# Causal attention with rotary embedding, normalisation and gated feed-forward layer

A Trainium2 kernel in raw Bass, and a series of changes to it. Each change is traced through the code, then its result is given.

The kernel builds one list with `make_plan`, and every engine walks it in the same order: projections, rotation, score units, products with `vs`, then output projection, normalisation and a gated feed-forward per chunk. Score units rotate over three PSUM tensors in `slots`, while most side work shares the `side` bank. Counting semaphores such as `product_ready`, `act_emptied` and `dve_emptied` order each matmul against the engine that empties its bank. Late in the plan a flag is computed, and each engine reads it through `flag_of`. If it is 0, all engines but GpSimd, which supplies the mask `causal` and `rstd`, run `careful`, which recomputes 16 heads for each of 16 tiles of 128 rows with a row maximum, normalises the tiles and rewrites `out`.

## The inputs

The reference program's inputs, by name, type and shape:

~~~text
L0_attn_x: float32 [2, 1024, 128]
L0_attn_qkv: float32 [384, 128]
L0_attn_wo: float32 [128, 128]
L0_ffn_w_gate: int32 [384, 128]
L0_ffn_w_up: int32 [384, 128]
L0_ffn_w_down: int32 [128, 384]
~~~

## The kernel

This version passes the check below. Parts that the changes do not touch are left out, as marked.

~~~python
from contextlib import ExitStack
import concourse.bass as bass
from concourse import mybir
F32 = mybir.dt.float32
BF16 = mybir.dt.bfloat16
I32 = mybir.dt.int32
ALU = mybir.AluOpType
ACT = mybir.ActivationFunctionType
AX_X, AX_XYZ = mybir.AxisListType.X, mybir.AxisListType.XYZ
P = 128
B, S, D = 2, 1024, 128
HEADS, DH = 16, 8
HID = 384
NHC = HID // P
C = 512
CT = C // P
HALVES = S // C
NCH = B * HALVES
NT = S // P
SCORE_SCALE = float(DH) ** -0.5
DEQUANT = 1.0 / 127.0
EPS = 1e-5
WINDOW, V_LIMIT = 1e20, 1e12
RING = 3
NP = 8
LAG = 4
SETS, GROUPS = 2, 2
SH = HEADS // SETS
TERMS = 9
ROWS = TERMS * DH
def group_units(half):
    units = []
    first = half * CT
    for i in range(first):
        for jp in range(2):
            units.append(([(jp, jl, i, 0, C, 0) for jl in range(2)], None, [i] if jp else []))
    for jp in range(2):
        units.append(([(jp, jl, first, 0, C, 0) for jl in range(2)], "first", [first] if jp else []))
    for jp in range(2):
        pieces = []
        for jl in range(2):
            pieces += [(jp, jl, first + 1, 0, 3 * P, P), (jp, jl, first + 3, 3 * P, P, 3 * P)]
        units.append((pieces, "outer", [first + 1, first + 3] if jp else []))
    units.append(([(jp, jl, first + 2, 2 * P * jp, 2 * P, 2 * P) for jp in range(2) for jl in range(2)],
                  "inner", [first + 2]))
    return units
def make_plan():
    def attend(b, half):
        units = group_units(half)
        return [("score", b, half, st, g, n, n == len(units) - 1 and g == 1)
                for st in range(SETS) for g in range(GROUPS) for n in range(len(units))]
    def prepare(c, at=0, step=1):
        items = [(at, ("xT", c)), (at + 1, ("q", c)), (at + 3, ("k", c)), (at + 5, ("v", c))]
        if c:
            items += [(at + 2 + step * i, ("rotate", c, i // 8, i % 8)) for i in range(16)]
        return items
    def finish(e, at):
        kinds = [("oT", e, 0), ("oT", e, 1), ("onT", e), ("proj", e), ("stats", e, 0), ("scale", e, 0), ("x1T", e),
                 ("gate", e, 0), ("up", e, 0), ("gate", e, 1), ("up", e, 1), ("gate", e, 2), ("up", e, 2),
                 ("down", e), ("stats", e, 1), ("scale", e, 1)]
        return list(zip(at, kinds))
    def weave(units, *extras):
        extra = sorted((x for xs in extras for x in xs), key=lambda x: x[0])
        out = []
        for i, u in enumerate(units):
            while extra and extra[0][0] <= i:
                out.append(extra.pop(0)[1])
            out.append(u)
        return out + [it for _, it in extra]
    plan = [("weights",)] + [it for _, it in prepare(0)[:4]] + [("load", 0), ("load", 1)]
    plan += weave(attend(0, 0), prepare(1, 1, 0.8))
    plan += weave(attend(0, 1), prepare(2, 0, 1.0), prepare(3, 18, 1.0),
                  [(25, ("ffnw", 0)), (26, ("ffnw", 1)), (27, ("ffnw", 2))],
                  finish(0, [28, 29, 30, 31, 32, 34, 36, 37, 38, 39, 41, 42, 44, 47, 48, 50]))
    plan += weave(attend(1, 1), finish(1, [7, 9, 11, 13, 14, 16, 19, 21, 23, 25, 27, 29, 31, 35, 36, 39]))
    plan += weave(attend(1, 0), finish(3, [6, 7, 8, 9, 10, 11, 12, 13, 14, 15, 16, 17, 18, 19.1, 19.2, 19.3]))
    out, due, seen, block = [], [], 0, 0
    total = sum(it[0] == "score" for it in plan)
    loads = []
    order = [(0, 0), (0, 1), (1, 1), (1, 0)]
    def split_for(k):
        b, half = order[k // 2]
        return all(("rotate", b * HALVES + h, 1, 7) in out for h in range(half + 1) if b or h)
    for it in plan:
        out.append(it)
        while loads and split_for(loads[0]):
            out.append(("load", loads.pop(0)))
        if it[0] != "score":
            continue
        due.append((seen + LAG, ("pv", seen)))
        if it[6]:
            if block + 2 < 2 * NCH:
                loads.append(block + 2)
            due.append((seen + LAG + 1, ("outputs", block)))
            block += 1
        while due and (due[0][0] <= seen or seen == total - 1):
            out.append(due.pop(0)[1])
        seen += 1
    last = [it for _, it in finish(2, [0] * 16)]
    return out + last[:3] + [("flag", None)] + last[3:]
def build(nc, x, qkv, wo, w_gate, w_up, w_down, cos_t, sin_t, out, stacks):
    plan = make_plan()
    tail = [it for it in plan if it[0] == "proj"][-1][1]
    slotted = [it for it in plan if it[0] in ("weights", "xT", "q", "k", "v", "ffnw", "score", "oT", "onT", "proj", "x1T",
                                              "flag", "gate", "up", "down")]
    side_items = [it for it in slotted if it[0] != "score" and not (it[0] in ("xT", "q", "k") and it[1] == 0)
                  and not (it[0] in ("oT", "onT", "proj", "x1T", "gate", "up", "down") and it[1] == tail)]
    scores = [it for it in plan if it[0] == "score"]
    units = {half: group_units(half) for half in range(HALVES)}
    blocks = []
    for it in scores:
        if it[1:4] not in blocks:
            blocks.append(it[1:4])
    finishing = [it[1] for it in plan if it[0] == "proj"]
    qk_items = [it for it in plan if it[0] in ("q", "k")]
    by_act = [it for it in slotted if it[0] in ("xT", "v", "ffnw", "onT", "x1T", "gate")
              or (it[0] == "up" and it[1] != tail)
              or (it[0] in ("q", "k") and it[1] > 0)]
    by_dve = [it for it in slotted if it[0] in ("weights", "oT", "proj", "down", "flag")]
    diagonal = [it for it in scores if units[it[2]][it[5]][1]]
    with ExitStack() as ctx:
        def sb(name, shape, dt=F32):
            return ctx.enter_context(nc.sbuf_tensor(name, shape, dt))
        def sem(name):
            return ctx.enter_context(nc.semaphore(name))
        slots = [ctx.enter_context(nc.psum_tensor(f"slot{i}", [P, 2, C], F32)) for i in range(RING)]
        o_acc = ctx.enter_context(nc.psum_tensor("o_acc", [P, C], F32))
        side = ctx.enter_context(nc.psum_tensor("side", [P, C], F32))
        ident = sb("ident", [P, P])
        x_sb = sb("x_sb", [P, B * NT, P])
        xT = sb("xT", [P, 2, C])
        w_qkv = sb("w_qkv", [P, 3, P])
        w_o = sb("w_o", [P, P])
        w_ffn_i = sb("w_ffn_i", [P, 3, HID], I32)
# ... lines 135 to 144 left out
        qs = sb("qs", [ROWS, 2, SH, C], BF16)
        ks = sb("ks", [ROWS, SETS, HALVES, SH, C], BF16)
        vs = sb("vs", [P, B * NT, SETS * 4, GROUPS, 32])
        p_sb = sb("p_sb", [P, NP, 2, C])
        o_sb = sb("o_sb", [P, SETS, C])
# ... lines 150 to 152 left out
        y = sb("y", [P, 2, CT, P])
        x1T = sb("x1T", [P, C])
        st6 = sb("st6", [P, CT, 6])
        mv = sb("mv", [P, CT, 2])
# ... lines 157 to 210 left out
        block = ctx.enter_context(nc.Block())
        def number(items, it):
            return items.index(it) + 1
        def home(it):
            if it[0] == "score":
                return slots[scores.index(it) % RING]
            if it in side_items:
                return side
            if it[1] == tail and it[0] not in ("xT", "q", "k"):
                bank, half = {"oT": (0, it[-1]), "onT": (1, 0), "proj": (1, 1), "x1T": (2, 1), "gate": (it[-1], 0),
                              "up": (it[-1], 1), "down": (0, 0)}[it[0]]
                return slots[bank][:, half]
            return {"q": slots[0][:, 0], "k": slots[0][:, 1], "xT": slots[1][:, 0]}[it[0]]
# ... lines 224 to 231 left out
        def flag_of(eng):
            eng.wait_ge(dve_emptied, number(by_dve, ("flag", None)))
            return eng.value_load(flag[0:1, 0:1], min_val=0, max_val=1)
        def careful(eng, head_work, tile_work):
            with eng.Fori(0, B) as b:
                with eng.Fori(0, HALVES) as half:
                    with eng.Fori(0, CT) as t:
                        tiles = b * NT + half * CT + t
                        with eng.Fori(0, HEADS // 2) as pair:
                            with eng.Fori(0, 2) as g:
                                head_work(b, half, t, pair, g, tiles * HEADS + pair * 2 + g)
                        if tile_work is not None:
                            tile_work(tiles)
        def last_product(k):
            return number(slotted, [i for i in scores if i[1:4] == blocks[k]][-1])
        def wait_product(eng, it):
            eng.wait_ge(product_ready, number(slotted, it))
        def wait_emptied(eng, it):
            if it[0] == "score":
                eng.wait_ge(zeros_masked, number(scores, it))
            elif it in by_act:
                eng.wait_ge(act_emptied, number(by_act, it))
            else:
                eng.wait_ge(dve_emptied, number(by_dve, it))
        chunk_rows = x.rearrange("b (c t p) d -> (b c) p t d", c=HALVES, p=P)
        out_rows = out.rearrange("b (c t p) d -> (b c) p t d", c=HALVES, p=P)
        def key_halves(k):
            b, half, st = blocks[k]
            had = {h for bb, h, ss in blocks[:k] if (bb, ss) == (b, st)}
            return [h for h in range(half + 1) if not had or h > max(had)]
        @block.sync
        def _(sp):
            sp.dma_start(w_qkv[:], qkv.rearrange("(t p) d -> p t d", p=P)).then_inc(w_qkv_loaded, 16)
            sp.dma_start(cos_sb[:], cos_t).then_inc(rope_loaded, 16)
            sp.dma_start(sin_sb[:], sin_t).then_inc(rope_loaded, 16)
            sp.dma_start(x_sb[:, CT:2 * CT, :], chunk_rows[1]).then_inc(x_loaded[1], 16)
            sp.dma_start(w_o[:], wo).then_inc(w_o_loaded, 16)
            for c in range(2, NCH):
                sp.dma_start(x_sb[:, c * CT:(c + 1) * CT, :], chunk_rows[c]).then_inc(x_loaded[c], 16)
            for n, w in enumerate((w_gate, w_up)):
                sp.dma_start(w_ffn_i[:, n, :].rearrange("p (t d) -> p t d", t=NHC),
                             w.rearrange("(t p) d -> p t d", p=P)).then_inc(w_ffn_loaded, 16)
            sp.dma_start(w_ffn_i[:, 2, :], w_down).then_inc(w_ffn_loaded, 16)
            for it in plan:
                if it[0] in ("q", "k") and it[1] == 0 or it[0] == "rotate" and it[3] == 7:
                    c = it[1]
                    n = it[2] if it[0] == "rotate" else "qk".index(it[0])
                    for part in range(3):
                        sp.wait_ge(part_ready, 3 * (2 * c + n) + part + 1)
                        sp.dma_start(stacks[c, n, part], parts[:, n, part]).then_inc(stack_written[c], 16)
                if it[0] == "load":
                    k = it[1]
                    b, half, st = blocks[k]
                    if k >= 2:
                        sp.wait_ge(product_ready, last_product(k - 2))
                    mine = slice(st * SH * C, (st + 1) * SH * C)
                    for h in key_halves(k):
                        c = b * HALVES + h
                        sp.wait_ge(stack_written[c], 6 * 16)
                        src = stacks[c, 1].rearrange("t (d h) s -> (t d) (h s)", d=DH)[:, mine]
                        sp.dma_start(ks[:, st, h].rearrange("p h s -> p (h s)"),
                                     src.unsqueeze(0).to_broadcast([3, 3 * DH, SH * C])).then_inc(stacks_loaded[k], 16)
                    c = b * HALVES + half
                    for part in range(3):
                        src = stacks[c, 0, part].rearrange("(d h) s -> d (h s)", d=DH)[:, mine]
                        sp.dma_start(qs[3 * DH * part:3 * DH * (part + 1), k % 2].rearrange("p h s -> p (h s)"),
                                     src.unsqueeze(0).to_broadcast([3, DH, SH * C])).then_inc(stacks_loaded[k], 16)
                if it[0] == "scale" and it[2] == 1:
                    e = finishing.index(it[1])
                    sp.wait_ge(rows_normalised, 2 * e + 2)
                    sp.dma_start(out_rows[it[1]], y[:, e % 2]).then_inc(out_written[e % 2], 16)
            ok = flag_of(sp)
            for i in range(2):
                sp.wait_ge(out_written[i], 16 * NCH // 2)
            def fetch(b, half, t, pair, g, n):
                sp.wait_ge(head_done, n + 1)
                rows_of = lambda c, i: stacks[c, i].rearrange("t (d h) s -> t d h s", d=DH)
                for h in range(HALVES):
                    src = stacks[bass.ds(b * HALVES + h, 1), 1].rearrange("o t (d h) s -> h (o t d) s", d=DH)
                    src = src[bass.ds(pair * 2 + g, 1)].to_broadcast([3, 3 * DH, C])
                    sp.dma_start(ks[:, 0, 0, h], src).then_inc(stacks_fetched, 16)
                for part in range(3):
                    src = stacks[bass.ds(b * HALVES + half, 1), 0, part].rearrange("o (d h) s -> h (o d) s", d=DH)
                    src = src[bass.ds(pair * 2 + g, 1), :, bass.ds(t * P, P)].to_broadcast([3, DH, P])
                    sp.dma_start(qs[3 * DH * part:3 * DH * (part + 1), 0, 0, 0:P], src).then_inc(stacks_fetched, 16)
            def send(tiles):
                sp.wait_ge(tile_rows, 5 * tiles + 5)
                sp.dma_start(out.rearrange("b s d -> (b s) d")[bass.ds(tiles * P, P)], row).then_inc(tile_written, 16)
            with sp.If(ok == 0):
                careful(sp, fetch, send)
                sp.wait_ge(tile_written, 16 + 16 * B * NT)
        def rotate_step(eng, nce, link, c, n, src, step):
            cs = slice(c % HALVES * C, (c % HALVES + 1) * C)
            if step == 0:
                if n == 1 or c:
                    eng.wait_ge(part_ready, 3 * (2 * c + n))
                link(nce.tensor_tensor(rot[:, 0], src[:], cos_sb[:, cs], ALU.mult))
            elif step in (1, 2):
                lo, hi = ((0, 64), (64, 0))[step - 1]
                link(nce.tensor_tensor(rot[lo:lo + 64, 1], src[hi:hi + 64], sin_sb[hi:hi + 64, cs], ALU.mult))
            elif step == 3:
                link(nce.tensor_tensor(qk[:, n], rot[:, 0], rot[:, 1], ALU.add))
            elif step == 4:
                if c > 0:
                    eng.wait_ge(stack_written[c - 1], 6 * 16)
                nce.tensor_copy(parts[:, n, 0], qk[:, n]).then_inc(part_ready, 1)
            elif step == 5:
                eng.wait_ge(part_ready, 3 * (2 * c + n) + 1)
                link(nce.tensor_tensor(rot[:, 0], qk[:, n], parts[:, n, 0], ALU.subtract))
            elif step == 6:
                nce.tensor_copy(parts[:, n, 1], rot[:, 0]).then_inc(part_ready, 1)
            else:
                eng.wait_ge(part_ready, 3 * (2 * c + n) + 2)
                nce.tensor_tensor(parts[:, n, 2], rot[:, 0], parts[:, n, 1], ALU.subtract).then_inc(part_ready, 1)
        @block.gpsimd
        def _(pool):
            chain = [0]
            def link(ins):
                chain[0] += 1
                ins.then_inc(pool_chain, 1)
                pool.wait_ge(pool_chain, chain[0])
# ... lines 353 to 358 left out
            last.then_inc(vs_preset, 1)
            link(nc.gpsimd.memset(vs[:, CT:B * NT], 0.0))
            for g in range(GROUPS):
                last = nc.gpsimd.memset(vs[:, CT:B * NT, :, g, 16 + 8 * g:24 + 8 * g], 1.0)
            last.then_inc(vs_preset, 1)
            link(nc.gpsimd.memset(minus_half[:], -0.5))
            pool.wait_ge(w_ffn_loaded, 48)
            nc.gpsimd.tensor_scalar(w_ffn, w_ffn_i[:], DEQUANT, None, ALU.mult).then_inc(ffn_dequantised, 1)
            done = {"masks": 0, "rstd": 0, "hidden": 0}
            for it in plan:
                kind = it[0]
                if kind == "rotate":
                    _, c, n, step = it
                    if step == 0:
                        pool.wait_ge(act_emptied, number(by_act, ("qk"[n], c)))
                    if step in (1, 2):
                        pool.wait_ge(causal_masked, done["masks"])
                        if done["rstd"]:
                            pool.wait_ge(rstd_ready, done["rstd"])
                        if done["hidden"]:
                            pool.wait_ge(hidden_ready, done["hidden"])
                    rotate_step(pool, nc.gpsimd, link, c, n, raw[:, n], step)
                elif kind == "score" and it in diagonal:
                    u = scores.index(it)
# ... lines 383 to 403 left out
                elif kind == "up" and it[1] != tail:
# ... lines 405 to 407 left out
                    if e:
                        pool.wait_ge(product_ready, number(slotted, ("down", finishing[e - 1])))
                    nc.gpsimd.tensor_tensor(hT[:, hc], gu[:, m, 1], eg[:, m], ALU.mult).then_inc(hidden_ready, 1)
                    done["hidden"] += 1
            with pool.If(flag_of(pool) == 0):
# ... lines 413 to 418 left out
                with pool.Fori(0, B * NT) as tiles:
                    for half in range(2):
                        pool.wait_ge(tile_rows, 5 * tiles + (1, 4)[half])
                        nc.gpsimd.tensor_tensor(rstd[:, 0:1], ve[:, 0:1], minus_half[:, 0:1],
                                                ALU.pow).then_inc(tile_rstd, 1)
        @block.scalar
        def _(act):
            act.dma_start(x_sb[:, 0:CT, :], chunk_rows[0]).then_inc(x_loaded[0], 16)
            for it in plan:
# ... lines 428 to 456 left out
                elif kind == "outputs":
# ... lines 458 to 460 left out
                    if k >= 2:
                        wait_product(act, ("oT", finishing[k // 2 - 1], k % 2))
                    nc.scalar.activation(o_sb[:, k % 2], o_acc[:], ACT.Copy).then_inc(o_copied, 1)
                elif kind == "onT":
                    e = finishing.index(it[1])
                    if e:
                        wait_product(act, ("proj", finishing[e - 1]))
                    nc.scalar.activation(o_n[:], home(it)[:], ACT.Copy).then_inc(act_emptied, 1)
                elif kind == "x1T":
                    e = finishing.index(it[1])
                    if e:
                        wait_product(act, ("up", finishing[e - 1], 2))
                    nc.scalar.activation(x1T[:], home(it)[:], ACT.Copy).then_inc(act_emptied, 1)
                elif kind == "gate":
                    n = 3 * finishing.index(it[1]) + it[2]
# ... lines 476 to 484 left out
            def head(b, half, t, pair, g, n):
                act.wait_ge(maximum_ready, n + 1)
                nc.scalar.activation(probs, masked, ACT.Exp, bias=shift, scale=SCORE_SCALE).then_inc(exponentiated, 1)
                act.wait_ge(transposed, n + 1)
                nc.scalar.activation(probsT, slots[1][:].rearrange("p a c -> p (a c)"),
                                     ACT.Copy).then_inc(keys_first, 1)
            def tile(tiles):
                act.wait_ge(tile_products, 5 * tiles + 1)
                nc.scalar.activation(attnT, side[:, 0:P], ACT.Copy).then_inc(tile_copies, 1)
                act.wait_ge(tile_products, 5 * tiles + 3)
                nc.scalar.activation(row_T, side[:, 0:P], ACT.Copy).then_inc(tile_copies, 1)
                act.wait_ge(tile_products, 5 * tiles + 4)
                nc.scalar.activation(row_eg, slots[0][:, 0, 0:HID], ACT.Tanh, scale=0.5).then_inc(tile_copies, 1)
            with act.If(flag_of(act) == 0):
                careful(act, head, tile)
        @block.vector
        def _(dve):
            chain = [0]
            def link(ins):
                chain[0] += 1
                ins.then_inc(dve_chain, 1)
                dve.wait_ge(dve_chain, chain[0])
            link(nc.vector.memset(in_range[:], 1.0))
            for it in plan:
# ... lines 509 to 536 left out
                elif kind == "oT":
# ... lines 538 to 545 left out
                    if e:
                        wait_product(dve, ("onT", finishing[e - 1]))
                    for g in range(GROUPS):
                        last = nc.vector.tensor_tensor(
# ... lines 550 to 576 left out
                elif kind == "stats":
                    e, which = finishing.index(it[1]), it[2]
                    dve.wait_ge(dve_emptied, number(by_dve, (("proj", "down")[which], it[1])))
                    if 2 * e + which:
                        dve.wait_ge(rows_normalised, 2 * e + which)
# ... lines 582 to 588 left out
                elif kind == "scale":
                    e, which = finishing.index(it[1]), it[2]
                    dve.wait_ge(rstd_ready, 2 * e + which + 1)
                    for t in range(CT):
                        last = nc.vector.tensor_scalar(y[:, e % 2, t], y[:, e % 2, t], mv[:, t, 0:1], rstd[:, t:t + 1],
                                                       ALU.subtract, ALU.mult)
                    last.then_inc(rows_normalised, 1)
                elif kind == "up" and it[1] == tail:
                    n = 3 * finishing.index(it[1]) + it[2]
                    dve.wait_ge(act_emptied, number(by_act, ("gate", *it[1:])))
                    link(nc.vector.tensor_scalar(eg[:, n % 2], eg[:, n % 2], 1.0, 0.5, ALU.add, ALU.mult))
                    link(nc.vector.tensor_tensor(eg[:, n % 2], home(("gate", *it[1:]))[:], eg[:, n % 2], ALU.mult))
                    wait_product(dve, it)
                    nc.vector.tensor_tensor(hT[:, it[2]], home(it)[:], eg[:, n % 2], ALU.mult).then_inc(hidden_ready, 1)
            def head(b, half, t, pair, g, n):
                dve.wait_ge(scored, n + 1)
                s = slots[0][:].rearrange("p a c -> p (a c)")
                done = (NT - 1) * P - half * C - t * P
                nc.vector.scalar_tensor_tensor(out=keep, in0=s, scalar=0.0, in1=causal[:, bass.ds(done, S)],
                                               op0=ALU.not_equal, op1=ALU.mult)
# ... lines 609 to 617 left out
                nc.vector.tensor_copy(v_head, vs[:].rearrange("p t j g r -> p t j (g r)")
                                      [:, bass.ds(b * NT, NT), bass.ds(pair, 1), bass.ds(g * (32 + DH), DH)]
                                      .rearrange("p t o d -> p t (o d)"))
                dve.wait_ge(exponentiated, n + 1)
                nc.vector.tensor_tensor(probs, probs, keep, ALU.mult)
                dve.drain()
                nc.vector.tensor_reduce(den, probs, AX_X, ALU.add)
                dve.drain()
                nc.vector.reciprocal(inv, den).then_inc(probs_ready, 1)
                dve.wait_ge(summed, n + 1)
                nc.vector.tensor_scalar(attn_rows[:, bass.ds(pair * (2 * DH) + g * DH, DH)], o_acc[:, 0:DH], inv, None,
                                        ALU.mult).then_inc(head_done, 1)
            def norm_stats():
                dve.drain()
                nc.vector.bn_stats(st6[:, 0], row)
                dve.drain()
                nc.vector.bn_aggr(mv[:, 0], st6[:, 0])
                dve.drain()
                nc.vector.tensor_scalar(ve[:, 0:1], mv[:, 0, 1:2], EPS, None, ALU.add).then_inc(tile_rows, 1)
            def norm_scale():
                nc.vector.tensor_scalar(row, row, mv[:, 0, 0:1], rstd[:, 0:1], ALU.subtract,
                                        ALU.mult).then_inc(tile_rows, 1)
            def tile(tiles):
                dve.wait_ge(tile_written, 16 * tiles + 16)
                dve.wait_ge(tile_products, 5 * tiles + 2)
                nc.vector.tensor_tensor(row, side[:, P:2 * P],
                                        x_sb[:, bass.ds(tiles, 1)].rearrange("p o d -> p (o d)"), ALU.add)
                norm_stats()
                dve.wait_ge(tile_rstd, 2 * tiles + 1)
                norm_scale()
                dve.wait_ge(tile_copies, 3 * tiles + 3)
                nc.vector.tensor_scalar(row_eg, row_eg, 1.0, 0.5, ALU.add, ALU.mult)
                dve.drain()
                nc.vector.tensor_tensor(row_eg, slots[0][:, 0, 0:HID], row_eg, ALU.mult)
                dve.drain()
                nc.vector.tensor_tensor(row_h, slots[1][:, 0, 0:HID], row_eg, ALU.mult).then_inc(tile_rows, 1)
                dve.wait_ge(tile_products, 5 * tiles + 5)
                nc.vector.tensor_tensor(row, side[:, 0:P], row, ALU.add)
                norm_stats()
                dve.wait_ge(tile_rstd, 2 * tiles + 2)
                norm_scale()
            with dve.If(flag_of(dve) == 0):
                dve.wait_ge(mask_ready, 2)
                nc.vector.memset(attnT, 0.0).then_inc(tile_written, 16)
                nc.vector.memset(attn_rows, 0.0).then_inc(head_done, 1)
                careful(dve, head, tile)
        @block.tensor
        def _(pe):
            def mm(o, lhsT, rhs, start=True, stop=True, **kw):
                return nc.tensor.matmul(o, lhsT, rhs, start=start, stop=stop, **kw)
            for it in plan:
                kind = it[0]
                if it in side_items[1:]:
                    wait_emptied(pe, side_items[side_items.index(it) - 1])
                if kind == "weights":
                    pe.wait_ge(ident_ready, 1)
                    pe.wait_ge(w_qkv_loaded, 16)
                    for n in range(3):
                        nc.tensor.transpose(side[:, n * P:(n + 1) * P], w_qkv[:, n], ident[:])
                    pe.wait_ge(w_o_loaded, 16)
                    last = nc.tensor.transpose(side[:, 3 * P:4 * P], w_o[:], ident[:])
                elif kind == "xT":
                    c = it[1]
# ... lines 681 to 708 left out
                elif kind == "pv":
# ... lines 710 to 712 left out
                    pieces, diag, done = units[half][n]
                    if not done:
                        continue
                    if diag:
                        pe.wait_ge(causal_masked, number(diagonal, scores[u]))
                    else:
                        pe.wait_ge(zeros_masked, u + 1)
                    if g == 0 and done[0] == 0:
                        pe.wait_ge(act_emptied, number(by_act, ("v", b * HALVES + half)))
                        if k:
                            pe.wait_ge(o_copied, k)
                    held = [(u + m, piece) for m in range(-1 if diag != "inner" else 0, 1)
                            for piece in units[half][n + m][0]]
                    for tile in done:
                        for v, (jp, jl, i, col, width, first) in held:
# ... lines 728 to 730 left out
                            last = mm(o_acc[32 * j:32 * j + 32, first:first + width],
                                      vs[:, b * NT + i, 4 * st + j, g, :],
                                      p_sb[:, v % NP, jl, col:col + width],
                                      start=(g == 0 and i == 0), stop=(block_ends and jp == 1 and jl == 1),
                                      skip_group_check=True)
                    last.then_inc(pv_done, 1 if diag == "inner" else 2)
                elif kind == "oT":
                    e, st = finishing.index(it[1]), it[2]
                    pe.wait_ge(o_copied, 2 * e + st + 1)
                    for t in range(CT):
                        last = nc.tensor.transpose(home(it)[:, t * P:(t + 1) * P], o_sb[:, st, t * P:(t + 1) * P],
                                                   ident[:])
                elif kind == "onT":
                    wait_emptied(pe, ("oT", it[1], 1))
                    for t in range(CT):
                        last = nc.tensor.transpose(home(it)[:, t * P:(t + 1) * P],
                                                   o_rows[:, t].rearrange("p a r -> p (a r)"), ident[:])
                elif kind == "proj":
                    wait_emptied(pe, ("onT", it[1]))
                    for t in range(CT):
                        last = mm(home(it)[:, t * P:(t + 1) * P], o_n[:, t * P:(t + 1) * P], woT[:])
                elif kind == "x1T":
                    e = finishing.index(it[1])
                    pe.wait_ge(rows_normalised, 2 * e + 1)
                    for t in range(CT):
                        last = nc.tensor.transpose(home(it)[:, t * P:(t + 1) * P], y[:, e % 2, t], ident[:])
                elif kind == "flag":
                    pe.wait_ge(fast_ok_ready, 1)
                    last = mm(side[0:1, 0:P], fast_ok[:, 2:3], ident[:])
                elif kind in ("gate", "up"):
                    wait_emptied(pe, ("x1T", it[1]))
                    last = mm(home(it)[:], ffT[:, ("gate", "up").index(kind), it[2] * P:(it[2] + 1) * P], x1T[:])
                elif kind == "down":
                    e = finishing.index(it[1])
                    pe.wait_ge(hidden_ready, 3 * e + 3)
                    for t in range(CT):
                        for hc in range(NHC):
                            last = mm(home(it)[:, t * P:(t + 1) * P], hT[:, hc, t * P:(t + 1) * P],
                                      ffT[:, 2, hc * P:(hc + 1) * P], start=(hc == 0), stop=(hc == NHC - 1))
                if it in slotted:
                    last.then_inc(product_ready, 1)
            def head(b, half, t, pair, g, n):
                pe.wait_ge(stacks_fetched, 80 * n + 80)
                for h in range(HALVES):
                    last = mm(slots[0][:, h], qs[:, 0, 0, 0:P], ks[:, 0, 0, h])
                last.then_inc(scored, 1)
                pe.wait_ge(probs_ready, n + 1)
                for i in range(NT):
                    last = nc.tensor.transpose(slots[1][:, i // CT, (i % CT) * P:(i % CT + 1) * P],
                                               probs[:, i * P:(i + 1) * P], ident[:])
                last.then_inc(transposed, 1)
                pe.wait_ge(keys_first, n + 1)
                for i in range(NT):
                    last = mm(o_acc[:, 0:DH], probsT[:, i * P:(i + 1) * P], v_head[:, i], start=i == 0, stop=i == NT - 1)
                last.then_inc(summed, 1)
            def tile(tiles):
                pe.wait_ge(head_done, HEADS * tiles + HEADS + 1)
                nc.tensor.transpose(side[:, 0:P], attn_rows, ident[:]).then_inc(tile_products, 1)
                pe.wait_ge(tile_copies, 3 * tiles + 1)
                mm(side[:, P:2 * P], attnT, woT[:]).then_inc(tile_products, 1)
                pe.wait_ge(tile_rows, 5 * tiles + 2)
                nc.tensor.transpose(side[:, 0:P], row, ident[:]).then_inc(tile_products, 1)
                pe.wait_ge(tile_copies, 3 * tiles + 2)
                for n in range(2):
                    for hc in range(NHC):
                        cs = slice(hc * P, (hc + 1) * P)
                        last = mm(slots[n][:, 0, cs], ffT[:, n, cs], row_T)
                last.then_inc(tile_products, 1)
                pe.wait_ge(tile_rows, 5 * tiles + 3)
                for hc in range(NHC):
                    cs = slice(hc * P, (hc + 1) * P)
                    last = mm(side[:, 0:P], row_h[:, cs], ffT[:, 2, cs], start=hc == 0, stop=hc == NHC - 1)
                last.then_inc(tile_products, 1)
            with pe.If(flag_of(pe) == 0):
                careful(pe, head, tile)
_INS = ["L0_attn_x", "L0_attn_qkv", "L0_attn_wo", "L0_ffn_w_gate", "L0_ffn_w_up", "L0_ffn_w_down"]
def rope_tables():
    import numpy as np
    inv = (1.0 / np.float32(10000.0) ** (np.arange(0, DH, 2, dtype=np.float32) / np.float32(DH))).astype(np.float32)
    ang = np.arange(S, dtype=np.float32)[:, None] * inv[None, :]
    d = np.arange(P) // HEADS
    cos = np.cos(ang).astype(np.float32).T[d % (DH // 2)]
    sin = np.sin(ang).astype(np.float32).T[d % (DH // 2)]
    sin = np.where((d < DH // 2)[:, None], sin, -sin).astype(np.float32)
    return np.ascontiguousarray(cos), np.ascontiguousarray(sin)
def kernel(**inputs):
    import numpy as _np
# ... lines 818 to 823 left out
    for name, a in [(n, inputs[n]) for n in _INS] + [("cos", cos), ("sin", sin)]:
        a = _np.ascontiguousarray(a)
        arrays[f"in_{name}_dram"] = a
        args.append(nc.dram_tensor(f"in_{name}_dram", a.shape, _mybir.dt.from_np(a.dtype), kind="ExternalInput").ap())
    args.append(nc.dram_tensor("out_0_dram", (B, S, D), F32, kind="ExternalOutput").ap())
    args.append(nc.dram_tensor("stacks_dram", (NCH, 2, 3, P, C), BF16, kind="Internal").ap())
    build(nc, *args)
    r = _run(nc, [arrays], core_ids=[0])
    return r.results[0]["out_0_dram"]
~~~

## The check

Each version is built for the chip and then run in the instruction-level simulator with its race detector on. The run must end, and the outputs must be finite and agree with the reference within bounds. A version can fail by a data race (a PSUM bank conflict among them), a semaphore race, a deadlock, NaN or inf, wrong values, a read of memory that it has not written, or a refusal by the build. The simulator fills memory that was never written with NaN and refuses most reads of bytes that still belong to an earlier tile.

## Change 1, to the kernel above

~~~diff
--- before.py
+++ after.py
@@ -20,7 +20,7 @@
 SCORE_SCALE = float(DH) ** -0.5
 DEQUANT = 1.0 / 127.0
 EPS = 1e-5
-WINDOW, V_LIMIT = 1e20, 1e12
+WINDOW, V_LIMIT = 2.0, 1e12
 RING = 3
 NP = 8
 LAG = 4
@@ -78,12 +78,11 @@
     total = sum(it[0] == "score" for it in plan)
     loads = []
     order = [(0, 0), (0, 1), (1, 1), (1, 0)]
-    def split_for(k):
-        b, half = order[k // 2]
-        return all(("rotate", b * HALVES + h, 1, 7) in out for h in range(half + 1) if b or h)
     for it in plan:
         out.append(it)
-        while loads and split_for(loads[0]):
+        while loads and any(("rotate", order[loads[0] // 2][0] * HALVES + h, 1, 7) in plan
+                            and ("rotate", order[loads[0] // 2][0] * HALVES + h, 1, 7) not in out
+                            for h in range(order[loads[0] // 2][1] + 1)) is False:
             out.append(("load", loads.pop(0)))
         if it[0] != "score":
             continue
@@ -100,11 +99,11 @@
     return out + last[:3] + [("flag", None)] + last[3:]
 def build(nc, x, qkv, wo, w_gate, w_up, w_down, cos_t, sin_t, out, stacks):
     plan = make_plan()
-    tail = [it for it in plan if it[0] == "proj"][-1][1]
+    finishing_last = [it for it in plan if it[0] == "proj"][-1][1]
     slotted = [it for it in plan if it[0] in ("weights", "xT", "q", "k", "v", "ffnw", "score", "oT", "onT", "proj", "x1T",
                                               "flag", "gate", "up", "down")]
     side_items = [it for it in slotted if it[0] != "score" and not (it[0] in ("xT", "q", "k") and it[1] == 0)
-                  and not (it[0] in ("oT", "onT", "proj", "x1T", "gate", "up", "down") and it[1] == tail)]
+                  and not (it[0] in ("oT", "onT", "proj", "x1T", "gate", "up", "down") and it[1] == finishing_last)]
     scores = [it for it in plan if it[0] == "score"]
     units = {half: group_units(half) for half in range(HALVES)}
     blocks = []
@@ -113,6 +112,7 @@
             blocks.append(it[1:4])
     finishing = [it[1] for it in plan if it[0] == "proj"]
     qk_items = [it for it in plan if it[0] in ("q", "k")]
+    tail = finishing[-1]
     by_act = [it for it in slotted if it[0] in ("xT", "v", "ffnw", "onT", "x1T", "gate")
               or (it[0] == "up" and it[1] != tail)
               or (it[0] in ("q", "k") and it[1] > 0)]
@@ -317,9 +317,9 @@
             def send(tiles):
                 sp.wait_ge(tile_rows, 5 * tiles + 5)
                 sp.dma_start(out.rearrange("b s d -> (b s) d")[bass.ds(tiles * P, P)], row).then_inc(tile_written, 16)
+                sp.wait_ge(tile_written, 16 * tiles + 16)
             with sp.If(ok == 0):
                 careful(sp, fetch, send)
-                sp.wait_ge(tile_written, 16 + 16 * B * NT)
         def rotate_step(eng, nce, link, c, n, src, step):
             cs = slice(c % HALVES * C, (c % HALVES + 1) * C)
             if step == 0:
@@ -638,7 +638,6 @@
                 nc.vector.tensor_scalar(row, row, mv[:, 0, 0:1], rstd[:, 0:1], ALU.subtract,
                                         ALU.mult).then_inc(tile_rows, 1)
             def tile(tiles):
-                dve.wait_ge(tile_written, 16 * tiles + 16)
                 dve.wait_ge(tile_products, 5 * tiles + 2)
                 nc.vector.tensor_tensor(row, side[:, P:2 * P],
                                         x_sb[:, bass.ds(tiles, 1)].rearrange("p o d -> p (o d)"), ALU.add)
@@ -658,7 +657,6 @@
                 norm_scale()
             with dve.If(flag_of(dve) == 0):
                 dve.wait_ge(mask_ready, 2)
-                nc.vector.memset(attnT, 0.0).then_inc(tile_written, 16)
                 nc.vector.memset(attn_rows, 0.0).then_inc(head_done, 1)
                 careful(dve, head, tile)
         @block.tensor
~~~

The change sets WINDOW to 2.0, rewrites the load gating and the naming of tail, drops the attnT memset, and moves the wait on tile_written from the vector engine's tile into send. Two things are to be checked: whether each overwrite of row stays ordered after the DMA that sends the previous tile, and whether the careful path gives reference values wherever the tighter WINDOW selects it.

In `tile` the vector engine writes `row` behind `dve.wait_ge(tile_products, 5 * tiles + 2)`. That product follows `pe.wait_ge(head_done, HEADS * tiles + HEADS + 1)`, so all 16 heads of the tile, and each head's scores need `stacks_fetched` from `fetch`. SP runs `fetch` for tile k + 1 after `send` for tile k, which ends in `sp.wait_ge(tile_written, 16 * tiles + 16)`. Each tile's DMA adds 16, so SP moves on once tile k's read of `row` is complete. Every overwrite is behind that, and the last wait, for 256, covers the end.

`nc.scalar.activation(attnT, side[:, 0:P], ACT.Copy)` fills `attnT` before `pe.wait_ge(tile_copies, 3 * tiles + 1)` lets it be read, so the dropped zeros reached no result. `head_done` still gets 1 from `attn_rows` plus 16 per tile, which meets 16 * tiles + 17. Sixteen tiles rewrite all 2048 rows.

The `any(...) is False` test equals `split_for`, as chunk 0 has no rotate item in `plan`. `finishing[-1]` names the same chunk as `finishing_last`.

Verdict: it passes the check.

Result: the version passed the check.

## Change 2, on top of change 1

~~~diff
--- before.py
+++ after.py
@@ -52,7 +52,8 @@
     def prepare(c, at=0, step=1):
         items = [(at, ("xT", c)), (at + 1, ("q", c)), (at + 3, ("k", c)), (at + 5, ("v", c))]
         if c:
-            items += [(at + 2 + step * i, ("rotate", c, i // 8, i % 8)) for i in range(16)]
+            items += [(at + 2 + step * i, ("rotate", c, 0, i)) for i in range(8)]
+            items += [(at + 2 + step * (i + 8), ("rotate", c, 1, i)) for i in range(8)]
         return items
     def finish(e, at):
         kinds = [("oT", e, 0), ("oT", e, 1), ("onT", e), ("proj", e), ("stats", e, 0), ("scale", e, 0), ("x1T", e),
@@ -317,9 +318,9 @@
             def send(tiles):
                 sp.wait_ge(tile_rows, 5 * tiles + 5)
                 sp.dma_start(out.rearrange("b s d -> (b s) d")[bass.ds(tiles * P, P)], row).then_inc(tile_written, 16)
-                sp.wait_ge(tile_written, 16 * tiles + 16)
             with sp.If(ok == 0):
                 careful(sp, fetch, send)
+                sp.wait_ge(tile_written, 16 * B * NT)
         def rotate_step(eng, nce, link, c, n, src, step):
             cs = slice(c % HALVES * C, (c % HALVES + 1) * C)
             if step == 0:
@@ -639,6 +640,7 @@
                                         ALU.mult).then_inc(tile_rows, 1)
             def tile(tiles):
                 dve.wait_ge(tile_products, 5 * tiles + 2)
+                dve.wait_ge(tile_written, 16 * tiles)
                 nc.vector.tensor_tensor(row, side[:, P:2 * P],
                                         x_sb[:, bass.ds(tiles, 1)].rearrange("p o d -> p (o d)"), ALU.add)
                 norm_stats()
@@ -657,7 +659,6 @@
                 norm_scale()
             with dve.If(flag_of(dve) == 0):
                 dve.wait_ge(mask_ready, 2)
-                nc.vector.memset(attn_rows, 0.0).then_inc(head_done, 1)
                 careful(dve, head, tile)
         @block.tensor
         def _(pe):
@@ -782,7 +783,7 @@
                     last = mm(o_acc[:, 0:DH], probsT[:, i * P:(i + 1) * P], v_head[:, i], start=i == 0, stop=i == NT - 1)
                 last.then_inc(summed, 1)
             def tile(tiles):
-                pe.wait_ge(head_done, HEADS * tiles + HEADS + 1)
+                pe.wait_ge(head_done, HEADS * tiles + HEADS)
                 nc.tensor.transpose(side[:, 0:P], attn_rows, ident[:]).then_inc(tile_products, 1)
                 pe.wait_ge(tile_copies, 3 * tiles + 1)
                 mm(side[:, P:2 * P], attnT, woT[:]).then_inc(tile_products, 1)
~~~

The change re-spells the rotate list, drops the attn_rows memset and its head_done increment, lowers the tensor engine's head_done wait, and replaces send's wait with one in the vector engine's tile. Two things are to be checked: whether the wait on tile_written for 16 * tiles protects row from the previous tile's DMA, and whether fetch's wait for n + 1 on head_done can be met from the first head on.

Each `send` adds 16 to `tile_written`, and tile k's `send` waits for `tile_rows` at 5k + 5, which the vector engine reaches only at the end of tile k. At `dve.wait_ge(tile_written, 16 * tiles)` in tile k, therefore, k DMAs can have been issued, and 16k means that all k have finished reading `row`. SP's closing wait of 16 * 16 = 256 agrees. `row` is protected.

`fetch` still holds `sp.wait_ge(head_done, n + 1)`. The memset's increment is deleted, and the one that remains is on the last `tensor_scalar` of the vector engine's `head`, 1 per finished head. `WINDOW` is 2.0 in the version it starts from, so the flag sends the engines into `careful`.

At n = 0 `head_done` is 0 and SP needs 1, so none of its 2 + 3 DMAs is issued. The tensor engine stands at `pe.wait_ge(stacks_fetched, 80 * n + 80)` with 0 of 80. The vector engine stands at `dve.wait_ge(scored, n + 1)`, ahead of that `tensor_scalar`. SP waits for the vector engine, that for the tensor engine, and that for SP: the circle is closed.

Verdict: it deadlocks.

Result: the version deadlocked.

~~~text
DeadlockException: Deadlock detected!
simulate(): machine quiescent with 12 timeline(s) still parked — deadlock:
  Core 0: SP waits for DVE, DVE waits for PE, PE waits for SP.
  The program has branches, so an instruction said to be still to come may never run.
  Core 0: SP is stuck at I-3881 (FusedRegOps, just before kernel.py:313): head_done (Sem131) is 0 and must be >= 1. DVE I-2170 (TensorScalarPtr, kernel.py:629) would add 1, but comes 21 instructions after I-2112, where DVE is stuck.
  Core 0: DVE is stuck at I-2112 (RegisterAlu, just before kernel.py:608): scored (Sem124) is 0 and must be >= 1. PE I-3784 (Matmult, kernel.py:666) would add 1, but comes 1 instruction after I-3783, where PE is stuck.
[cut]
~~~

## Change 3, on top of change 1

~~~diff
--- before.py
+++ after.py
@@ -52,7 +52,8 @@
     def prepare(c, at=0, step=1):
         items = [(at, ("xT", c)), (at + 1, ("q", c)), (at + 3, ("k", c)), (at + 5, ("v", c))]
         if c:
-            items += [(at + 2 + step * i, ("rotate", c, i // 8, i % 8)) for i in range(16)]
+            items += [(at + 2 + step * i, ("rotate", c, 0, i)) for i in range(8)]
+            items += [(at + 2 + step * (i + 8), ("rotate", c, 1, i)) for i in range(8)]
         return items
     def finish(e, at):
         kinds = [("oT", e, 0), ("oT", e, 1), ("onT", e), ("proj", e), ("stats", e, 0), ("scale", e, 0), ("x1T", e),
@@ -317,9 +318,9 @@
             def send(tiles):
                 sp.wait_ge(tile_rows, 5 * tiles + 5)
                 sp.dma_start(out.rearrange("b s d -> (b s) d")[bass.ds(tiles * P, P)], row).then_inc(tile_written, 16)
-                sp.wait_ge(tile_written, 16 * tiles + 16)
             with sp.If(ok == 0):
                 careful(sp, fetch, send)
+                sp.wait_ge(tile_written, 16 + 16 * B * NT)
         def rotate_step(eng, nce, link, c, n, src, step):
             cs = slice(c % HALVES * C, (c % HALVES + 1) * C)
             if step == 0:
@@ -638,6 +639,7 @@
                 nc.vector.tensor_scalar(row, row, mv[:, 0, 0:1], rstd[:, 0:1], ALU.subtract,
                                         ALU.mult).then_inc(tile_rows, 1)
             def tile(tiles):
+                dve.wait_ge(tile_written, 16 * tiles + 16)
                 dve.wait_ge(tile_products, 5 * tiles + 2)
                 nc.vector.tensor_tensor(row, side[:, P:2 * P],
                                         x_sb[:, bass.ds(tiles, 1)].rearrange("p o d -> p (o d)"), ALU.add)
@@ -657,6 +659,7 @@
                 norm_scale()
             with dve.If(flag_of(dve) == 0):
                 dve.wait_ge(mask_ready, 2)
+                nc.vector.memset(attnT, 0.0).then_inc(tile_written, 16)
                 nc.vector.memset(attn_rows, 0.0).then_inc(head_done, 1)
                 careful(dve, head, tile)
         @block.tensor
~~~

The change re-spells the rotate list, restores the attnT memset with its tile_written increment, and moves the row wait from send back to the vector engine's tile with an offset of 16. Two things are to be checked: whether the increments of tile_written add up to what each wait in tile and at the end expects, and whether the attnT memset is ordered before the scalar engine's first write of attnT.

`nc.vector.memset(attnT, 0.0).then_inc(tile_written, 16)` gives 16 ahead of the loops, and each `send` adds 16 behind `sp.wait_ge(tile_rows, 5 * tiles + 5)`. At its wait in tile k the vector engine has made none of tile k's five `tile_rows` increments, so k DMAs are the most that can be issued and 16 + 16k is the ceiling. `dve.wait_ge(tile_written, 16 * tiles + 16)` asks for all of it. The memset meets tile 0, and tile 1 also needs the first DMA complete. SP's closing 16 + 16 * 16 = 272 is the memset plus 16 tiles, so the sums agree.

The scalar engine writes `attnT` after `act.wait_ge(tile_products, 5 * tiles + 1)`. In tile 0 the transpose that raises it waits for `head_done` at 17: 1 from the `attn_rows` memset and 16 from heads. Each head's increment follows a `dve.drain()`, and by the Trainium skill's page "PSUM — Partial Sum Buffer" a drain waits until the engine is fully idle. The memset is complete by then.

The two rotate comprehensions yield the same items at the same positions, so the plan is unchanged.

Verdict: it passes the check.

Result: the version passed the check.

## Change 4, on top of change 3

~~~diff
--- before.py
+++ after.py
@@ -20,7 +20,7 @@
 SCORE_SCALE = float(DH) ** -0.5
 DEQUANT = 1.0 / 127.0
 EPS = 1e-5
-WINDOW, V_LIMIT = 2.0, 1e12
+WINDOW, V_LIMIT = 1e20, 1e12
 RING = 3
 NP = 8
 LAG = 4
@@ -305,7 +305,7 @@
             for i in range(2):
                 sp.wait_ge(out_written[i], 16 * NCH // 2)
             def fetch(b, half, t, pair, g, n):
-                sp.wait_ge(head_done, n + 1)
+                sp.wait_ge(head_done, n)
                 rows_of = lambda c, i: stacks[c, i].rearrange("t (d h) s -> t d h s", d=DH)
                 for h in range(HALVES):
                     src = stacks[bass.ds(b * HALVES + h, 1), 1].rearrange("o t (d h) s -> h (o t d) s", d=DH)
@@ -320,7 +320,7 @@
                 sp.dma_start(out.rearrange("b s d -> (b s) d")[bass.ds(tiles * P, P)], row).then_inc(tile_written, 16)
             with sp.If(ok == 0):
                 careful(sp, fetch, send)
-                sp.wait_ge(tile_written, 16 + 16 * B * NT)
+                sp.wait_ge(tile_written, 16 * B * NT)
         def rotate_step(eng, nce, link, c, n, src, step):
             cs = slice(c % HALVES * C, (c % HALVES + 1) * C)
             if step == 0:
@@ -639,8 +639,8 @@
                 nc.vector.tensor_scalar(row, row, mv[:, 0, 0:1], rstd[:, 0:1], ALU.subtract,
                                         ALU.mult).then_inc(tile_rows, 1)
             def tile(tiles):
-                dve.wait_ge(tile_written, 16 * tiles + 16)
                 dve.wait_ge(tile_products, 5 * tiles + 2)
+                dve.wait_ge(tile_written, 16 * tiles)
                 nc.vector.tensor_tensor(row, side[:, P:2 * P],
                                         x_sb[:, bass.ds(tiles, 1)].rearrange("p o d -> p (o d)"), ALU.add)
                 norm_stats()
@@ -659,8 +659,6 @@
                 norm_scale()
             with dve.If(flag_of(dve) == 0):
                 dve.wait_ge(mask_ready, 2)
-                nc.vector.memset(attnT, 0.0).then_inc(tile_written, 16)
-                nc.vector.memset(attn_rows, 0.0).then_inc(head_done, 1)
                 careful(dve, head, tile)
         @block.tensor
         def _(pe):
@@ -785,7 +783,7 @@
                     last = mm(o_acc[:, 0:DH], probsT[:, i * P:(i + 1) * P], v_head[:, i], start=i == 0, stop=i == NT - 1)
                 last.then_inc(summed, 1)
             def tile(tiles):
-                pe.wait_ge(head_done, HEADS * tiles + HEADS + 1)
+                pe.wait_ge(head_done, HEADS * tiles + HEADS)
                 nc.tensor.transpose(side[:, 0:P], attn_rows, ident[:]).then_inc(tile_products, 1)
                 pe.wait_ge(tile_copies, 3 * tiles + 1)
                 mm(side[:, P:2 * P], attnT, woT[:]).then_inc(tile_products, 1)
~~~

The change returns WINDOW to 1e20, removes the attnT and attn_rows memsets with their increments, and lowers the waits on head_done and tile_written to match. Two things are to be checked: whether every wait on head_done and tile_written drops by exactly the increment removed, and whether the first fetch into ks and qs remains ordered after the main path's last reads of them.

Two increments go: 1 on `head_done` and 16 on `tile_written`. `fetch` now waits for n in place of n + 1, and the tensor engine's `tile` for `HEADS * tiles + HEADS`. The vector engine's `tile` waits for `16 * tiles`, and SP's last wait falls from 272 to 256. Each drops by exactly what was removed: head n needs n finished heads, and tile k needs k completed sends. The zeros are not missed, since 16 heads of 8 columns fill `attn_rows` before its transpose and the scalar engine fills `attnT` before its product.

At n = 0 `sp.wait_ge(head_done, n)` passes at once. Ahead of it SP waits for both `out_written` semaphores at 32. The last of those four DMAs follows `rows_normalised` at 8, and the `stats` before it waits for the tail's `down`. On the tensor engine `down` is queued behind every score matmul, and the Trainium skill's page "TensorE: Matmul & The Clock Gate" states that matmuls complete in program order. The reads of `ks` and `qs` are over.

`WINDOW` is back at the first kernel's 1e20, and the order holds whether or not the `If` opens.

Verdict: it passes the check.

Result: the version passed the check.

## Change 5, on top of change 3

~~~diff
--- before.py
+++ after.py
@@ -305,7 +305,7 @@
             for i in range(2):
                 sp.wait_ge(out_written[i], 16 * NCH // 2)
             def fetch(b, half, t, pair, g, n):
-                sp.wait_ge(head_done, n + 1)
+                sp.wait_ge(head_done, n)
                 rows_of = lambda c, i: stacks[c, i].rearrange("t (d h) s -> t d h s", d=DH)
                 for h in range(HALVES):
                     src = stacks[bass.ds(b * HALVES + h, 1), 1].rearrange("o t (d h) s -> h (o t d) s", d=DH)
@@ -320,7 +320,7 @@
                 sp.dma_start(out.rearrange("b s d -> (b s) d")[bass.ds(tiles * P, P)], row).then_inc(tile_written, 16)
             with sp.If(ok == 0):
                 careful(sp, fetch, send)
-                sp.wait_ge(tile_written, 16 + 16 * B * NT)
+                sp.wait_ge(tile_written, 16 * B * NT)
         def rotate_step(eng, nce, link, c, n, src, step):
             cs = slice(c % HALVES * C, (c % HALVES + 1) * C)
             if step == 0:
@@ -639,8 +639,8 @@
                 nc.vector.tensor_scalar(row, row, mv[:, 0, 0:1], rstd[:, 0:1], ALU.subtract,
                                         ALU.mult).then_inc(tile_rows, 1)
             def tile(tiles):
-                dve.wait_ge(tile_written, 16 * tiles + 16)
                 dve.wait_ge(tile_products, 5 * tiles + 2)
+                dve.wait_ge(tile_written, 16 * tiles)
                 nc.vector.tensor_tensor(row, side[:, P:2 * P],
                                         x_sb[:, bass.ds(tiles, 1)].rearrange("p o d -> p (o d)"), ALU.add)
                 norm_stats()
@@ -659,8 +659,6 @@
                 norm_scale()
             with dve.If(flag_of(dve) == 0):
                 dve.wait_ge(mask_ready, 2)
-                nc.vector.memset(attnT, 0.0).then_inc(tile_written, 16)
-                nc.vector.memset(attn_rows, 0.0).then_inc(head_done, 1)
                 careful(dve, head, tile)
         @block.tensor
         def _(pe):
@@ -785,7 +783,7 @@
                     last = mm(o_acc[:, 0:DH], probsT[:, i * P:(i + 1) * P], v_head[:, i], start=i == 0, stop=i == NT - 1)
                 last.then_inc(summed, 1)
             def tile(tiles):
-                pe.wait_ge(head_done, HEADS * tiles + HEADS + 1)
+                pe.wait_ge(head_done, HEADS * tiles + HEADS)
                 nc.tensor.transpose(side[:, 0:P], attn_rows, ident[:]).then_inc(tile_products, 1)
                 pe.wait_ge(tile_copies, 3 * tiles + 1)
                 mm(side[:, P:2 * P], attnT, woT[:]).then_inc(tile_products, 1)
~~~

The change removes the attnT and attn_rows memsets with their increments and lowers the waits on head_done and tile_written, keeping WINDOW at 2.0. Two things are to be checked: whether the first head's writes to ks, qs and slots stay ordered after the main path's reads without the memset's increment, and whether the wait on tile_written for 16 * tiles keeps row intact until its DMA has read it.

Ahead of `careful`, SP waits for `out_written` at 32 on each `y` buffer. The fourth output DMA follows `rows_normalised` at 8, whose `stats` waits for the tail's `down`. That `down` waits for `hidden_ready` at 12, raised by the tail's `up` steps after they read `slots` and after `act_emptied` covers each `gate`. The score matmuls that read `ks` and `qs` stand before `down` on the tensor engine. So `fetch` may pass `sp.wait_ge(head_done, n)` at n = 0 at once, and the first write of `slots[0]` waits for its 5 DMAs through `stacks_fetched` at 80. For n > 0 the wait means n finished heads, so both buffers have been read.

`tile_written` now rises only with `send`, 16 per tile. In tile k the vector engine meets `dve.wait_ge(tile_written, 16 * tiles)` before its first write of `row`, while tile k's own `send` still waits for `tile_rows` at 5k + 5. At most k DMAs are issued, so 16k is reached when all have completed; the Trainium skill's page "DMA: Bandwidth & Descriptors" says only the full 16 means that. `row` stays intact, and 256 closes the count.

Verdict: it passes the check.

Result: the version passed the check.
